# A change to a kernel

A Trainium2 kernel in Tile. Each change is traced through the code before it is run; then its result is given, and at the end why.

## The inputs

From the reference program:

~~~python
kernel_name = 'mk_cond_resid_d2_seqx_r2_6e4bb0'
_drawn_inputs = setup_inputs
def setup_inputs(seed: int=0):
    np.random.seed(seed)
    _w = jnp.asarray
    def _rec_inputs():
        import jax
        import jax.numpy as jnp
        _rk = jax.random.key(seed)
        x = -1.528e-05 + 0.9999 * jax.random.normal(jax.random.fold_in(_rk, 1), (128, 128, 512), jnp.float32)
        _lenS = 128 - jax.random.randint(jax.random.fold_in(_rk, 7), (128,), 0, max(1, 128 // 4) + 1, jnp.int32)
        _lenS2 = 128 - jax.random.randint(jax.random.fold_in(_rk, 8), (128,), 0, max(1, 128 // 4) + 1, jnp.int32)
        cond_1024 = -0.00608245 + 1.00131 * jax.random.normal(jax.random.fold_in(_rk, 11), (128, 512), jnp.float32)
        return (x, cond_1024)
    x, cond_1024 = _rec_inputs()
    def _L0_cond_setup():
        import jax, jax.numpy as jnp
        import numpy as np
        LATENT = 512
        key = jax.random.key(seed)
        k1, k2, k3, k4 = jax.random.split(key, 4)
        B, T, D = (64, 256, LATENT)
        h_t = jax.random.normal(k1, (B, D), dtype=jnp.float32)
        z = jax.random.normal(k2, (B, T, D), dtype=jnp.float32)
        bound = 1.0 / np.sqrt(2 * D)
        W = jax.random.uniform(k3, (D, 2 * D), minval=-bound, maxval=bound, dtype=jnp.float32)
        b = jax.random.uniform(k4, (D,), minval=-bound, maxval=bound, dtype=jnp.float32)
        alpha = jnp.full((D,), 0.1, dtype=jnp.float32)
        return {'h_t': h_t, 'z': z, 'W': W, 'b': b, 'alpha': alpha}
    _L0_cond_all = _L0_cond_setup()
    _L0_cond_in = {k: v for k, v in _L0_cond_all.items() if k in ('W', 'b', 'alpha')}
    del _L0_cond_all
    def _L1_cond_setup():
        import jax, jax.numpy as jnp
        import numpy as np
        N, T, D, H = (64, 256, 512, 512)
        key = jax.random.key(seed)
        k1, k2, k3, k4 = jax.random.split(key, 4)
        x = jax.random.normal(k1, (N, T, D), dtype=jnp.float32)
        h0 = jax.random.normal(k2, (N, H), dtype=jnp.float32)
        Wx = jax.random.normal(k3, (D, H), dtype=jnp.float32) / jnp.sqrt(jnp.float32(D))
        Wh = jax.random.normal(k4, (H, H), dtype=jnp.float32) / jnp.sqrt(jnp.float32(H))
        b = jnp.zeros((H,), dtype=jnp.float32)
        return {'x': x, 'h0': h0, 'Wx': Wx, 'Wh': Wh, 'b': b}
    _L1_cond_all = _L1_cond_setup()
    _L1_cond_in = {k: v for k, v in _L1_cond_all.items() if k in ('Wx', 'Wh', 'b')}
    del _L1_cond_all
    return {'x': x, 'cond_1024': cond_1024, 'L0_cond_W': _L0_cond_in['W'], 'L0_cond_b': _L0_cond_in['b'], 'L0_cond_alpha': _L0_cond_in['alpha'], 'L1_cond_Wx': _L1_cond_in['Wx'], 'L1_cond_Wh': _L1_cond_in['Wh'], 'L1_cond_b': _L1_cond_in['b']}
def setup_inputs(seed=0):
    import zlib
    import numpy as np
    out = dict(_drawn_inputs(seed))
    spreads = {'L0_cond_alpha': (0.10000000149011612, 0.6), 'L1_cond_b': (0.0, 0.1)}
    factors = {'L0_cond_b': 26.719}
    for name, (base, spread) in spreads.items():
        noise = np.random.default_rng([zlib.crc32(name.encode()), seed]).standard_normal(out[name].shape)
        drawn = base * np.exp(spread * noise) if base else spread * noise
        out[name] = jnp.asarray(drawn.astype(out[name].dtype))
    for name, factor in factors.items():
        out[name] = (out[name] * factor).astype(out[name].dtype)
    return out
~~~

## The kernel

This version passes the check below.

~~~python
from contextlib import ExitStack
import concourse.bass as bass
import concourse.tile as tile
from concourse import mybir
from concourse._compat import with_exitstack
F32 = mybir.dt.float32
AF = mybir.ActivationFunctionType
ALU = mybir.AluOpType
@with_exitstack
def kernel_body(
    ctx: ExitStack,
    tc: tile.TileContext,
    x: bass.AP,
    cond: bass.AP,
    w0: bass.AP,
    b0: bass.AP,
    alpha: bass.AP,
    wx1: bass.AP,
    wh1: bass.AP,
    b1: bass.AP,
    out: bass.AP,
):
    nc = tc.nc
    N, T, D = x.shape
    P = 128
    C = D // P
    Q = 4
    S = 32
    G = 4
    H = G // 2
    NG = T // G
    AHEAD = 2 * G
    LAG = 2 * G + 1
    assert N == P and D == Q * C * S and T % G == 0
    const = ctx.enter_context(tc.tile_pool(name="const", bufs=1))
    xpool = ctx.enter_context(tc.tile_pool(name="xpool", bufs=5))
    opool = ctx.enter_context(tc.tile_pool(name="opool", bufs=3))
    tpool = ctx.enter_context(tc.tile_pool(name="tpool", bufs=5))
    spool = ctx.enter_context(tc.tile_pool(name="spool", bufs=1))
    cpool = ctx.enter_context(tc.tile_pool(name="cpool", bufs=1))
    hpool = ctx.enter_context(tc.tile_pool(name="hpool", bufs=2))
    psum = ctx.enter_context(tc.tile_pool(name="psum", bufs=1, space=bass.MemoryType.PSUM))
    plan = []
    def at(time, fn, *args):
        plan.append((time, len(plan), fn, args))
    STATE, PRODUCT, DEEP = 3.57, 1.73, 1.56
    FLAT = ("a", 1), ("b", 0)
    def cost(layer, g):
        return PRODUCT if (layer, g) in FLAT else DEEP
    OUTER = 1, 2, 6, 5, 7, 3, 4
    def shares(t):
        g, k = divmod(t, G)
        if t <= 2 * G:
            return {
                0: [(0, 1, OUTER[6:])], 2: [(0, 2, OUTER[:2])], 3: [(0, 2, OUTER[2:4])], 4: [(0, 2, OUTER[4:6])],
                5: [(0, 2, OUTER[6:]), (1, 0, OUTER[:1])], 6: [(1, 0, OUTER[1:3])], 7: [(1, 0, OUTER[3:5])],
                8: [(1, 0, OUTER[5:])],
            }.get(t, [])
        if g == NG - 1:
            said = (
                [(1, g - 2, OUTER[4:])], [(1, g - 1, OUTER[:2])],
                [(1, g - 1, OUTER[2:4])], [(1, g - 1, OUTER[4:])],
            )[k]
        elif t >= T:
            said = [(1, NG - 1, ((1,), (2, 6), (5,), (3,), (7,), (4,))[t - T])] if t < T + 6 else []
        else:
            said = (
                [(1, g - 2, OUTER[4:])], [(0, g + 1, OUTER[:4])],
                [(0, g + 1, OUTER[4:])], [(1, g - 1, OUTER[:4])],
            )[k]
        return [x for x in said if 0 <= x[1] < NG]
    start, clock = [], 25.8
    for t in range(T + LAG + 4):
        start.append(clock)
        layers = (t < T) + (t >= LAG)
        busy = STATE * layers + (STATE if t < 2 else 0.0)
        for layer, g, which in shares(t):
            busy += cost("ab"[layer], g) * len(which)
        clock += max(busy, STATE + (3.0 if t < T else 0.7))
    x_in = {}
    x_view = x.rearrange("(a i) t (q r) -> t q i a r", i=S, q=Q)
    o_view = out.rearrange("(a i) t (q r) -> t q i a r", i=S, q=Q)
    both = (nc.sync, nc.scalar)
    def load_x(t, engines=(nc.sync,)):
        x_in[t] = xpool.tile([P, C, P], F32, tag="x", name=f"x_{t}")
        for q in range(Q):
            engines[q % len(engines)].dma_start(out=x_in[t][q * S : (q + 1) * S], in_=x_view[t, q])
    def store(t, o):
        for q in range(Q):
            engine = both[q % 2] if t == T - 1 else nc.sync
            engine.dma_start(out=o_view[t, q], in_=o[q * S : (q + 1) * S])
    w_in = {}
    def load_w0(h, name, chunks=None, engines=both):
        view = w0.rearrange("(a i) (h q r) -> h q i a r", i=S, h=2, q=Q)[h]
        if name not in w_in:
            tile_ = tpool.tile([P, C, G, P], F32, tag="T", name=f"{name}_in")
            w_in[name] = tile_.rearrange("p a m r -> p (a m) r")
        for m in (None,) if chunks is None else chunks:
            rows_ = slice(None) if m is None else slice(m, None, C)
            for q in range(Q):
                engines[q % len(engines)].dma_start(
                    out=w_in[name][q * S : (q + 1) * S, rows_], in_=view[q][:, rows_]
                )
    def load_w1(w, name):
        view = w.rearrange("(q c j) n -> q j c n", q=Q, c=C)
        tile_ = tpool.tile([P, C, G, P], F32, tag="T", name=f"{name}_in")
        w_in[name] = tile_.rearrange("p c m r -> p c (m r)")
        for q in range(Q):
            nc.sync.dma_start(out=w_in[name][q * S : (q + 1) * S], in_=view[q])
    rows = const.tile([S, 3, S], F32, tag="rows", name="rows")
    turned = const.tile([S, 3, S], F32, tag="turned", name="turned")
    per_feature = const.tile([P, 3, C], F32, tag="per_feature", name="per_feature")
    leak = const.tile([P, C], F32, tag="leak", name="leak")
    cond_in = opool.tile([P, C, P], F32, tag="o", name="cond_in")
    condT = const.tile([P, C, P], F32, tag="condT", name="condT")
    def clear_small():
        nc.gpsimd.memset(condT, 0.0)
        nc.gpsimd.memset(rows, 0.0)
    def load_small():
        for i, v in enumerate((b0, alpha, b1)):
            nc.gpsimd.dma_start(
                out=rows[: Q * C, i], in_=v.rearrange("(a j) -> a j", j=S)
            )
    def load_cond():
        cond_view = cond.rearrange("(a i) (q r) -> q i a r", i=S, q=Q)
        for q in range(Q):
            both[q % 2].dma_start(out=cond_in[q * S : (q + 1) * S], in_=cond_view[q])
    def warm_up():
        ps = [L1.state_bank(-1, half) for half in range(2)]
        for n in range(5):
            nc.tensor.matmul(
                ps[n % 2].rearrange("p m b -> p (m b)"), condT[:, 0], condT[:, 0:2].rearrange("p c b -> p (c b)"),
                start=True, stop=True,
            )
    def small_vectors():
        nc.vector.transpose(turned, rows)
        for q in range(Q):
            nc.vector.tensor_copy(
                per_feature[q * S : (q + 1) * S], turned[:, :, q * C : (q + 1) * C]
            )
        nc.vector.tensor_scalar(leak, per_feature[:, 1], -1.0, 1.0, ALU.mult, ALU.add)
    def from_natural(dst, src):
        nc.vector.transpose(
            dst.rearrange("p c (a i) -> p c a i", i=S), src.rearrange("p a (c j) -> p c a j", j=S)
        )
    def to_natural(dst, src):
        nc.vector.transpose(
            dst.rearrange("p a (c j) -> p c a j", j=S), src.rearrange("p c (a i) -> p c a i", i=S)
        )
    def transpose_w0(w_T, name, kc=slice(0, C), m=slice(0, C)):
        nc.vector.transpose(
            w_T[:, kc, m].rearrange("p x (q i) -> p x q i", i=S),
            w_in[name].rearrange("p (q m) (c j) -> p c m q j", q=Q, j=S)[:, kc, m],
        )
    def permute_w1(w_P, name, kc):
        nc.scalar.copy(
            w_P[:, kc].rearrange("p m (q j) -> p m q j", q=Q),
            w_in[name][:, kc].rearrange("p (q m j) -> p m q j", q=Q, m=C),
        )
    PAIRS = {
        "left": {1: (0, 0), 2: (0, 1), 4: (1, 1)}, "right": {1: (0, 0), 2: (1, 0), 3: (1, 1)},
    }
    SUM = {5: 0, 6: 1, 7: 2, 3: 3}
    COMBINATION = {5: 0, 6: 1, 7: 2, 4: 3}
    INNER = 1, 2, 6, 3, 7, 4, 5
    def sums(eng, out, a, which):
        one, two, op = {
            5: (lambda: a(1, 0), lambda: a(1, 1), ALU.add),
            6: (lambda: out(5), lambda: a(0, 0), ALU.subtract),
            7: (lambda: a(0, 0), lambda: a(1, 0), ALU.subtract),
            3: (lambda: a(0, 1), lambda: out(6), ALU.subtract),
        }[which]
        eng.tensor_tensor(out(which), one(), two(), op)
    def combinations(eng, out, b, which):
        one, two = {
            5: (lambda: b(0, 1), lambda: b(0, 0)),
            6: (lambda: b(1, 1), lambda: out(0)),
            7: (lambda: b(1, 1), lambda: b(0, 1)),
            4: (lambda: b(1, 0), lambda: out(1)),
        }[which]
        eng.tensor_tensor(out(COMBINATION[which]), one(), two(), ALU.subtract)
    sets = {}
    shared = {}
    def pair_of(which):
        return "56" if which in (5, 6) else "73"
    def buffer(key, kind, shape):
        if (key, kind) not in shared:
            shared[key, kind] = spool.tile(shape, F32, tag=kind, name=f"{kind}_{key[0]}_{key[1]}")
        return shared[key, kind]
    class Layer:
        def __init__(self, name, X, V):
            self.name, self.X, self.V = name, X, V
            self.kept, self.parts, self.state = {}, {}, {}
            self.w = const.tile([P, C, C, P], F32, tag=f"w{name}", name=f"w{name}")
            self.wh = const.tile([P, C, C, P], F32, tag=f"wh{name}", name=f"wh{name}")
            self.wc = const.tile([P, 4, 2, 2, P], F32, tag=f"wc{name}", name=f"wc{name}")
            self.raw = const.tile([P, 3, 4, P], F32, tag=f"wr{name}", name=f"wr{name}")
            self.nested = const.tile([P, 4, 4, P], F32, tag=f"wn{name}", name=f"wn{name}")
        def block(self, k, n):
            return self.w[:, 2 * k : 2 * k + 2, 2 * n : 2 * n + 2, :]
        def combine_weights(self, which, eng):
            combinations(eng, lambda j: self.wc[:, j], self.block, which)
        def combine_raw(self, which, eng):
            w = self.w.rearrange("p (k a) (n b) f -> p a b k n f", a=2, b=2)
            combinations(eng, lambda j: self.raw[:, 0, j], lambda a, b: w[:, a, b, 0, 0], which)
            combinations(eng, lambda j: self.raw[:, 1:3, j], lambda a, b: w[:, a, b, 1], which)
        def combine_nested(self, which, eng):
            combinations(eng, lambda j: self.nested[:, :, j], lambda a, b: self.wc[:, :, a, b], which)
        def act(self, g, i, k):
            return ring[g][:, 2 * k : 2 * k + 2, H * i : H * i + H, :]
        def sum_of(self, g, which):
            return buffer((self.name, g), "S" + pair_of(which), [P, 2, 2, H, P])[:, SUM[which] % 2]
        def add_up(self, g, which, eng):
            sums(eng, lambda j: self.sum_of(g, j), lambda i, k: self.act(g, i, k), which)
        def add_up_raw(self, g, row, which, eng):
            x = ring[g].rearrange("p (k a) (i b) n -> p b a i k n", a=2, b=2)
            if row == 0:
                out = buffer((self.name, g), "R12", [P, 2, 4, P])
                sums(eng, lambda j: out[:, :, SUM[j]], lambda b, a: x[:, b, a, 0], which)
            else:
                out = buffer((self.name, g), "R4", [P, 4, P])
                sums(eng, lambda j: out[:, SUM[j]], lambda b, a: x[:, b, a, 1, 1], which)
        def add_up_nested(self, g, pair, which, eng):
            S = shared[(self.name, g), "S" + pair]
            out = buffer((self.name, g), "N" + pair, [P, 2, 4, P])
            sums(eng, lambda j: out[:, :, SUM[j]], lambda b, a: S[:, :, a, b], which)
        def left(self, g, outer, i=None):
            if outer in SUM:
                if i is None:
                    return self.sum_of(g, outer)
                if i in SUM:
                    return shared[(self.name, g), "N" + pair_of(outer)][:, SUM[outer] % 2, SUM[i]]
                b, a = PAIRS["left"][i]
                return self.sum_of(g, outer)[:, a, b]
            row, col = PAIRS["left"][outer]
            if i is None:
                return self.act(g, row, col)
            if i in SUM:
                r = shared[(self.name, g), "R12" if row == 0 else "R4"]
                return r[:, col, SUM[i]] if row == 0 else r[:, SUM[i]]
            b, a = PAIRS["left"][i]
            return ring[g][:, 2 * col + a, 2 * row + b]
        def right(self, outer, i=None):
            if outer in COMBINATION:
                o = COMBINATION[outer]
                if i is None:
                    return self.wc[:, o]
                if i in COMBINATION:
                    return self.nested[:, o, COMBINATION[i]]
                return self.wc[(slice(None), o) + PAIRS["right"][i]]
            k, n = PAIRS["right"][outer]
            if i is None:
                return self.block(k, n)
            if i in COMBINATION:
                return self.raw[:, k + n, COMBINATION[i]]
            a, b = PAIRS["right"][i]
            return self.w[:, 2 * k + a, 2 * n + b]
        def multiply(self, g, outer, tag, first):
            if first:
                sets[tag] = psum.tile([P, 8, P], F32, tag=tag, name=f"{tag}_{self.name}_{g}_{outer}")
            if (self.name, g) in FLAT:
                ps = sets[tag][:, 0:4].rearrange("p (m h) b -> p m (h b)", m=2)
                a, w = self.left(g, outer), self.right(outer)
                for m in range(2):
                    for c in range(2):
                        nc.tensor.matmul(
                            ps[:, m], w[:, c, m, :], a[:, c],
                            start=first and m == 0 and c == 0, stop=c == 1, skip_group_check=True,
                        )
                return
            for n, i in enumerate(INNER):
                nc.tensor.matmul(
                    sets[tag][:, n], self.right(outer, i), self.left(g, outer, i),
                    start=first and n % 4 == 0, stop=True, skip_group_check=True,
                )
        def places(self, g):
            return slice(0, 4 if (self.name, g) in FLAT else 7)
        def keep(self, g, i, tag):
            self.kept[i] = spool.tile([P, 7, P], F32, tag=f"k_{i}", name=f"k{self.name}_{g}_{i}")
            n = self.places(g)
            nc.scalar.copy(self.kept[i][:, n], sets[tag][:, n])
        def part(self, g, i, half):
            if (g, i) not in self.parts:
                name = "b" if g == 1 else self.name
                self.parts[g, i] = cpool.tile(
                    [P, 2, 7, P], F32, tag=f"c{name}_{i}", name=f"c{self.name}_{g}_{i}"
                )
            return self.parts[g, i][:, half]
        def add(self, g, i, half, tag, kept):
            n = self.places(g)
            nc.vector.tensor_tensor(self.part(g, i, half)[:, n], sets[tag][:, n], self.kept[kept][:, n], ALU.add)
        def last(self, g, tag):
            n = self.places(g)
            nc.scalar.copy(self.part(g, 1, 0)[:, n], sets[tag][:, n])
        def products(self, g, which, time):
            X, V = self.X, self.V
            plan_of = {
                1: (X, True, self.keep, (g, "p1", X)),
                5: (V, True, self.keep, (g, "p5", V)),
                6: (X, False, self.keep, (g, "u2", X)),
                3: (V, False, self.add, (g, 0, 1, V, "u2")),
                7: (X, False, self.add, (g, 1, 1, X, "p5")),
                2: (V, True, self.add, (g, 0, 0, V, "p1")),
                4: (X, False, self.last, (g, X)),
            }
            for i in which:
                tag, first, fn, args = plan_of[i]
                at(time, self.multiply, g, i, tag, first)
                time += cost(self.name, g)
                at(time + 0.05, fn, *args)
            return time
        def gather(self, g, i, eng):
            c = self.parts[g, i]
            eng.tensor_tensor(c[:, :, 2:4], c[:, :, 2:4], c[:, :, 0:7:6], ALU.add)
            eng.tensor_tensor(c[:, :, 4], c[:, :, 4], c[:, :, 2], ALU.add)
        def terms(self, t, half):
            g, k = divmod(t, G)
            c = self.part(g, k // H, half)
            if (self.name, g) in FLAT:
                return (c[:, k % H : 4 : H],)
            if k % H == 0:
                return c[:, 0:3:2], c[:, 1:4:2]
            return c[:, 5:7], c[:, 4:5].broadcast_to([P, 2, P])
        def state_bank(self, t, half):
            tag = "b" if self.name == "a" and t in (1, 3) else self.name
            self.state[t, half] = psum.tile([P, 2, P], F32, tag=f"r{half}{tag}", name=f"r{half}{self.name}_{t}")
            return self.state[t, half]
        def banks(self, t, half):
            if self.name == "b" and (t, half) == (T - 1, 1):
                return [(self.state[t, half], slice(0, 1)), (L0.state[t + 1, half], slice(1, 2))]
            return [(self.state[t, half], slice(0, 2))]
        def seed(self, t, half):
            self.state_bank(t, half)
            if self.name == "b" and (t, half) == (T - 1, 1):
                L0.state_bank(t + 1, half)
            for ps, m in self.banks(t, half):
                nc.scalar.copy(ps[:, m], self.terms(t, half)[0][:, m])
        def seed_second(self, t, half):
            for ps, m in self.banks(t, half):
                for term in self.terms(t, half)[1:]:
                    nc.vector.tensor_tensor(ps[:, m], ps[:, m], term[:, m], ALU.add)
        def state_product(self, t, half, h):
            alone = (t, half) not in self.state
            ps = self.state_bank(t, half) if alone else self.state[t, half]
            order = ((0, 0), (0, 1), (1, 0), (1, 1), (0, 2), (0, 3), (1, 2), (1, 3))
            banks = self.banks(t, half)
            if len(banks) == 2:
                order = sorted(order)
            for n, (m, c) in enumerate(order):
                nc.tensor.matmul(
                    banks[m * (len(banks) - 1)][0][:, m], self.wh[:, c, 2 * half + m, :], h[t - 1][:, c],
                    start=alone and n == 0, stop=c == C - 1, skip_group_check=True,
                )
        def state_products(self, t, h):
            for c in (0, 1), (2, 3):
                for half in range(2):
                    banks = self.banks(t, half)
                    for m in range(2):
                        for n in c:
                            nc.tensor.matmul(
                                banks[m * (len(banks) - 1)][0][:, m], self.wh[:, n, 2 * half + m, :], h[t - 1][:, n],
                                start=False, stop=n == C - 1, skip_group_check=True,
                            )
        def input_product(self, t, half, blocks=(0, 1)):
            g, k = divmod(t, G)
            ps = self.state_bank(t, half) if 0 in blocks else self.state[t, half]
            for m in blocks:
                for c in range(C):
                    nc.tensor.matmul(
                        ps[:, m], self.w[:, c, 2 * half + m, :], ring[g][:, c, k],
                        start=c == 0 and m == 0, stop=False, skip_group_check=True,
                    )
    L0, L1 = Layer("a", "A", "B"), Layer("b", "B", "A")
    ring = {}
    h0, h1 = {-1: condT}, {-1: condT}
    two = (slice(0, 2), slice(2, 4))
    def prepare_x(t):
        g, k = divmod(t, G)
        if k == 0:
            ring[g] = tpool.tile([P, C, G, P], F32, tag="T", name=f"T_{g}")
        from_natural(ring[g][:, :, k, :], x_in.pop(t))
    def at_of(t):
        g, k = divmod(t, G)
        return ring[g][:, :, k]
    def gate0(t, i):
        if i == 0:
            h0[t] = hpool.tile([P, C, P], F32, tag="h0", name=f"h0_{t}")
        gate = L0.state[t, i]
        for m in range(2):
            f = 2 * i + m
            nc.scalar.activation(
                gate[:, m], gate[:, m], AF.Sigmoid, bias=per_feature[:, 0, f : f + 1]
            )
    def mix0(t, i):
        gate = L0.state.pop((t, i))
        nc.vector.tensor_tensor(gate, gate, at_of(t)[:, two[i]], ALU.mult)
        for m in range(2):
            f = 2 * i + m
            nc.vector.scalar_tensor_tensor(
                h0[t][:, f], h0[t - 1][:, f], leak[:, f : f + 1], gate[:, m], ALU.mult, ALU.add
            )
    def tanh0(t, i):
        nc.scalar.activation(h0[t][:, two[i]], h0[t][:, two[i]], AF.Tanh)
    def residual(t, h, part=slice(None), eng=None):
        (eng or nc.gpsimd).tensor_tensor(at_of(t)[:, part], at_of(t)[:, part], h[t][:, part], ALU.add)
    def tanh1(t, i):
        if i == 0:
            h1[t] = hpool.tile([P, C, P], F32, tag="h1", name=f"h1_{t}")
        banks = L1.banks(t, i)
        for m in range(2):
            f = 2 * i + m
            ps = banks[m * (len(banks) - 1)][0]
            nc.scalar.activation(h1[t][:, f], ps[:, m], AF.Tanh, bias=per_feature[:, 2, f : f + 1])
    def finish_part(t, part):
        if part.start == 0:
            x_in["o"] = opool.tile([P, C, P], F32, tag="o", name=f"o_{t}")
        residual(t, h1, part, nc.vector)
        nc.vector.transpose(
            x_in["o"].rearrange("p a (c j) -> p c a j", j=S)[:, part],
            at_of(t)[:, part].rearrange("p c (a i) -> p c a i", i=S),
        )
        if part.stop == C:
            store(t, x_in["o"])
    def finish(t):
        o = opool.tile([P, C, P], F32, tag="o", name=f"o_{t}")
        to_natural(o, at_of(t))
        store(t, o)
    at(0.0, clear_small)
    at(0.01, warm_up)
    at(0.1, load_x, 0, both)
    at(0.2, load_w0, 1, "wz", (0,))
    at(0.21, load_w0, 1, "wz", (1,), (nc.gpsimd,))
    at(0.22, load_w0, 1, "wz", (2, 3))
    at(0.3, load_x, 1, (nc.gpsimd,))
    at(0.31, load_x, 4, (nc.gpsimd,))
    at(0.4, load_x, 5, both)
    at(0.41, load_x, 6, (nc.gpsimd,))
    at(0.42, load_small)
    at(3.6, prepare_x, 0)
    at(3.7, load_x, 7, both)
    at(3.8, load_w0, 0, "wh0")
    at(4.0, load_cond)
    for m in range(C):
        at(5.2 + 1.2 * m, transpose_w0, L0.w, "wz", slice(0, C), m)
        at(6.0 + 1.2 * m, L0.input_product, 0, m // 2, (m % 2,))
    at(10.3, prepare_x, 1)
    at(10.31, load_x, 2)
    at(11.8, L0.input_product, 1, 0)
    at(13.6, L0.input_product, 1, 1)
    for t, time in ((4, 12.5), (5, 13.2), (6, 15.1), (7, 15.8)):
        at(time, prepare_x, t)
    at(12.51, load_x, 3)
    for i, time in ((5, 11.0), (6, 14.0), (7, 18.0), (4, 18.7)):
        at(time, L0.combine_weights, i, nc.vector)
    for i, time, eng in ((5, 16.5, nc.vector), (6, 17.2, nc.vector), (3, 17.9, nc.gpsimd), (7, 18.0, nc.gpsimd)):
        at(time, L0.add_up, 1, i, eng)
    L0.products(1, OUTER[:6], 15.4)
    for kc in range(C):
        at(20.5 + 0.6 * kc, transpose_w0, L0.wh, "wh0", kc)
    at(23.0, from_natural, condT, cond_in)
    at(23.01, small_vectors)
    for half in range(2):
        at(start[0] + STATE + PRODUCT + 0.1 + 1.8 * half, L0.input_product, 2, half)
        at(start[1] + STATE + 0.1 + 1.8 * half, L0.input_product, 3, half)
    at(start[0] - 1.0, prepare_x, 2)
    at(start[0] + 5.5, prepare_x, 3)
    at(start[0] - 0.5, load_w1, wx1, "wx")
    at(start[0] + 8.8, load_w1, wh1, "wh1")
    for kc in range(C):
        at(start[2] + 5.5 + 0.1 * kc, permute_w1, L1.w, "wx", kc)
        at(start[4 + kc // 2] + 5.4 + 0.1 * kc, permute_w1, L1.wh, "wh1", kc)
    for n, i in enumerate((5, 6, 7, 4)):
        at(start[0] + 0.2 + 0.01 * n, L0.combine_raw, i, nc.vector)
        at(start[0] - 5 + n, L0.combine_nested, i, nc.gpsimd)
        at(start[3] + 1.0 + 0.01 * n, L1.combine_weights, i, nc.gpsimd)
        at(start[6] + 6.0 + 0.01 * n, L1.combine_nested, i, nc.gpsimd)
        at(start[10] + 1.0 + 0.01 * n, L1.combine_raw, i, nc.gpsimd)
    for n, i in enumerate((5, 6, 3, 7)):
        at(start[0] + 9.6 + 0.1 * n, L0.add_up, 2, i, (nc.vector, nc.gpsimd)[n // 2])
        at(start[1] + 4.9 + 0.01 * n, L0.add_up_raw, 2, 0, i, nc.vector)
        at(start[1] + 6.0 + 0.01 * n, L0.add_up_nested, 2, "56", i, nc.vector)
        at(start[2] + 4.4 + 0.1 * n, L0.add_up_nested, 2, "73", i, nc.vector)
        at(start[3] + 4.4 + 0.01 * n, L0.add_up_raw, 2, 1, i, nc.vector)
        at(start[4] + 4.4 + 0.01 * n, L1.add_up, 0, i, nc.gpsimd)
    def sum_up(layer, g, outer, b, c):
        for n, i in enumerate((5, 6, 3, 7)):
            at(outer[n // 2] + 0.1 * n, layer.add_up, g, i, nc.gpsimd)
            at(b + 0.1 + 0.01 * n, layer.add_up_raw, g, 0, i, nc.vector)
            at(b + (3.3, 3.31, 5.1, 5.11)[n], layer.add_up_nested, g, "56", i, nc.vector)
            at(c + 0.1 + 0.01 * n, layer.add_up_nested, g, "73", i, nc.vector)
            at(c + (3.3, 3.31, 5.1, 5.11)[n], layer.add_up_raw, g, 1, i, nc.vector)
    for t in range(T + LAG):
        g, k = divmod(t, G)
        now = start[t]
        if AHEAD <= t + AHEAD < T:
            at(start[0] - (1.9, 1.8, 0.9, 0.8)[t] if t < G else now + 0.01, load_x, t + AHEAD)
        if t < T:
            for i in range(2):
                end = now + STATE * (1 + i) / 2
                at(now + STATE * i / 2, L0.state_product, t, i, h0)
                at(end + 0.05, gate0, t, i)
                at(end + 0.5, mix0, t, i)
                at(end + (1.845 if (t, i) == (LAG, 1) else 1.75), tanh0, t, i)
                if G <= t + 1 < T:
                    at(end + 1.85, L0.seed, t + 1, i)
                    at(now + (6.5 if t > 2 * G else 5.6), L0.seed_second, t + 1, i)
            at(end + 1.847, residual, t, h0)
            now += STATE
        if t == 1:
            now += STATE
        u = t - LAG
        if u == -1:
            for i in range(2):
                at(start[t + 1] + 0.05, L1.seed, 0, i)
                at(start[t + 1] + 1.4, L1.seed_second, 0, i)
        if u >= 0:
            for i in range(2):
                end = now + STATE * (1 + i) / 2
                if t < T + 6:
                    at(now + STATE * i / 2, L1.state_product, u, i, h1)
                elif i == 0:
                    at(now, L1.state_products, u, h1)
                    end += STATE / 4
                at(end + 0.05, tanh1, u, i)
                if u + 1 < T:
                    if (u + 1) % G:
                        copy, add = end + 0.6, end + 1.05
                    else:
                        copy, add = (start[t + 1] + 0.05, start[t + 1] + 1.4) if t + 1 < T else (end + 0.8, end + 1.2)
                    at(copy, L1.seed, u + 1, i)
                    at(add, L1.seed_second, u + 1, i)
            if u == T - 1:
                for n, part in enumerate((two[0], slice(2, 3), slice(3, 4))):
                    at(end + (-STATE / 4 + 0.5, 0.6, 0.7)[n], finish_part, u, part)
            else:
                at(end + 0.7, residual, u, h1)
                at(start[t + 1] + 6.35 if t + 1 < T else start[T] + 5.1 if t + 1 == T else end + 1.4, finish, u)
            now += STATE
        for layer, group, which in shares(t):
            now = (L0, L1)[layer].products(group, which, now)
        if t < G:
            at(start[0] + (6.2, 6.9, 8.0, 9.5)[t], prepare_x, t + AHEAD)
        elif t + AHEAD < T:
            at(start[t + 1] + 6.4, prepare_x, t + AHEAD)
        if k == G - 1 and 2 <= g + 1 < NG:
            at(start[t] - 0.9, L0.gather, g + 1, 0, nc.vector)
            at(start[t + 1] + (0.5 if g == 1 else -0.9), L0.gather, g + 1, 1, nc.vector)
        if k == 1 and 1 <= g - 2 < NG - 2:
            at(start[t] - 0.9, L1.gather, g - 2, 0, nc.vector)
            at(start[t + 1] - 0.9, L1.gather, g - 2, 1, nc.vector)
        if k == 0 and 3 <= g + 1 < NG:
            sum_up(L0, g + 1, (start[t] + 9.0, start[t + 1] + 9.0), start[t + 1], start[t + 2])
        if k == 2 and 1 <= g - 1 < NG - 2:
            sum_up(L1, g - 1, (start[t] + 9.0, start[t + 1] + 9.0), start[t + 1], start[t + 2])
    sum_up(L1, NG - 2, (start[T - G] + 5.5, start[T - G + 1] + 2.0), start[T - G + 1] + 3.2, start[T - G + 2] + 3.2)
    end = start[T - 1] + STATE + 2.0
    for n, i in enumerate((5, 6, 3, 7)):
        at(start[T - 1] + 0.1 + 0.01 * n, L1.add_up_raw, NG - 1, 0, i, nc.vector)
        at(end + 0.1 * n + 3.0 * (n // 2), L1.add_up, NG - 1, i, nc.gpsimd)
        at(start[T] + 0.1 + 0.01 * n, L1.add_up_nested, NG - 1, "56", i, nc.vector)
        at(start[T + 1] + 0.1 + 0.01 * n, L1.add_up_nested, NG - 1, "73", i, nc.vector)
        at(start[T + 2] + 0.1 + 0.01 * n, L1.add_up_raw, NG - 1, 1, i, nc.vector)
    at(start[T] - 0.4, L1.gather, NG - 2, 0, nc.vector)
    at(start[T] + 5.0, L1.gather, NG - 2, 1, nc.vector)
    at(start[T + 4] + 0.1, L1.gather, NG - 1, 0, nc.vector)
    at(start[T + 6] + 1.2, L1.gather, NG - 1, 1, nc.vector)
    with tc.manual_schedule():
        for _, _, fn, args in sorted(plan, key=lambda p: p[:2]):
            fn(*args)
_INS = [
    "x", "cond_1024", "L0_cond_W", "L0_cond_b", "L0_cond_alpha",
    "L1_cond_Wx", "L1_cond_Wh", "L1_cond_b",
]
_OUTS = [((128, 128, 512), "float32")]
def kernel(**inputs):
    import numpy as _np
    import concourse.bacc as _bacc
    import concourse.tile as _tile
    from concourse import mybir as _mybir
    from concourse.bass_utils import run_bass_kernel_spmd as _run
    nc = _bacc.Bacc("TRN2", target_bir_lowering=False, num_devices=1)
    arrays, args = {}, []
    for name in _INS:
        a = _np.ascontiguousarray(inputs[name])
        arrays[f"in_{name}_dram"] = a
        args.append(nc.dram_tensor(f"in_{name}_dram", a.shape, _mybir.dt.from_np(a.dtype), kind="ExternalInput").ap())
    for i, (shape, dtype) in enumerate(_OUTS):
        dt = _mybir.dt.from_np(_np.dtype(dtype))
        args.append(nc.dram_tensor(f"out_{i}_dram", shape, dt, kind="ExternalOutput").ap())
    with _tile.TileContext(nc) as tc:
        kernel_body(tc, *args)
    r = _run(nc, [arrays], core_ids=[0])
    got = tuple(r.results[0][f"out_{i}_dram"] for i in range(len(_OUTS)))
    return got[0]
~~~

## The check

Each version is built for the chip and then run in the instruction-level simulator with its race detector on. The run must end, and the outputs must be finite and agree with the reference within bounds. A version can fail by a data race, a semaphore race, a deadlock, NaN or inf, wrong values, a read of memory that it has not written, or a refusal by the build. The simulator fills memory that was never written with NaN and refuses most reads of bytes that still belong to an earlier tile. Tile gives a tile its slot at its first write; tiles of one tag take their slots in the order in which the code first writes them, while other ready work may be reordered; a deadlock over slots is found when the kernel is built.

## Change 1, to the kernel above

~~~diff
--- before.py
+++ after.py
@@ -523,8 +523,10 @@
                     end += STATE / 4
                 at(end + 0.05, tanh1, u, i)
                 if u + 1 < T:
-                    if (u + 1) % G:
-                        copy, add = end + 0.6, end + 1.05
+                    if t >= T + 6:
+                        copy, add = end + 0.45, end + 0.6
+                    elif (u + 1) % G:
+                        copy, add = end + 0.6, end + (1.75 if (t, i) == (T - 1, 1) else 1.05)
                     else:
                         copy, add = (start[t + 1] + 0.05, start[t + 1] + 1.4) if t + 1 < T else (end + 0.8, end + 1.2)
                     at(copy, L1.seed, u + 1, i)
~~~

### Trace

1. Diff, in order.
   - New first branch `if t >= T + 6`: `copy = end + 0.45`, `add = end + 0.6`. It touches L1 seeds for the last steps, PSUM tags `r0b`, `r1b`, `r1a`, and tiles `cb_1`.
   - The old `if` becomes `elif (u + 1) % G`, and `add` becomes `end + 1.75` when `(t, i) == (T - 1, 1)`. It touches one `L1.seed_second` call on the vector queue and the `c` tile that it reads.
   - No shape, tag or index changes. The plan is sorted by time under `manual_schedule`, so a time is a position in program order.

2. First branch, trips. T = 128 and LAG = 9, so t runs to 136. With `u + 1 < T`, only t = 134 (u = 125) and t = 135 (u = 126) enter. For i = 0, `end` = now + 1.785 + 0.8925 = now + 2.6775; for i = 1 it is now + 3.57. At t = 134: tanh1(125,0) at 2.73, seed(126,0) at 3.13, seed_second at 3.28; tanh1(125,1) at 3.62, seed(126,1) at 4.02, seed_second at 4.17. `start[135]` is now + max(3.57, 4.27) = now + 4.27.

3. Does a seed take a state bank before its reader? tanh1(u,i) at end + 0.05 precedes the seed at end + 0.45, for both halves. The product matmuls are all issued at `now`, earlier still. The bank order closes.

4. Does moving seed_second(126,1) across the matmuls matter? Before, it stood at 4.62, after `state_products` at 4.27; now it stands at 4.17, before them. The matmuls use `start=False`, and the Trainium skill's PSUM page says vector writes leave the written bits alone and matmuls add where the bit is set. Earlier state matmuls set these columns, so either order gives the same sum up to rounding.

5. Are the terms ready for seed(126,0)? It reads `parts[31, 1]`. Product 4 of group 31 is at t = 133: `last` at start[133] + 3.57 + 1.56 + 0.05 = 5.18, which is start[134] + 0.05. `L1.gather` of NG - 1, part 1 is at start[134] + 1.2, and the seed is at 3.13. Seed(127,1) also takes `r1a`, whose last L0 user at t = 127 is long past. This branch closes.

6. Second branch, the one altered trip: t = 127, i = 1, u = 118, u + 1 = 119, and 119 % 4 = 3, so the `elif` holds. `now` = start[127] + 3.57, because the L0 step comes first. `end` = start[127] + 7.14. Seed(119,1) is at 7.74; seed_second(119,1) moves from 8.19 to 8.89.

7. Is it still before its matmuls? busy = 7.14 + 3 × 1.56 = 11.82, so `state_product(119, ...)` begins at start[127] + 11.82 or later. That closes.

8. What does seed_second(119,1) read? divmod(119, 4) = (29, 3), so `c = self.part(29, 1, 1)`. Group 29 is not in FLAT; k % H = 1 gives `c[:, 5:7], c[:, 4:5].broadcast_to(...)`. The second term is a real read of the tile `cb_1_29`, tag `cb_1`, in `cpool` with `bufs=1`.

9. When does the next `cb_1` tile get its first write? For t = 127, g = NG - 1 and k = 3: `(1, g - 1, OUTER[4:])`, which is group 30 with products (7, 3, 4). Products begin at 7.14. Product 7 is `self.add, (g, 1, 1, X, "p5")`, placed at 7.14 + 1.56 + 0.05 = 8.75. Earlier shares for group 30 were 1, 2, 6 and 5, which touch only `keep` and part 0. So the add at 8.75 is the first write of `cb_1_30`.

10. Compare: the old read at 8.19 preceded 8.75; the new one at 8.89 follows it. The one slot of `cb_1` cannot pass to group 30 until every accessor of group 29's tile is done, seed_second(119,1) among them. Both are `nc.vector.tensor_tensor`, and the manual schedule keeps the vector order. The Trainium skill's PSUM page states that the vector queue is strict FIFO. The add waits for a read that stands behind it on its own queue.

11. Can another line free it? `self.parts` is keyed by (g, i), so the late read still names the old tile rather than the new one, and there is no second buffer. The cycle is independent of timing. Nothing earlier in the plan changed, so this is met first, as a slot deadlock at build. The forecast is a deadlock; a race or stale values would need the slot to be handed over, which it is not.

Verdict before the run: it deadlocks (chance of passing: 3 in 100).

### Result

The version deadlocked.

~~~text
DeadlockException: Deadlock detected!
Tile cb_30_1_15416 (needed by I-15417, InstTensorTensor from kernel.py::291) is waiting for a slot of tag 'cb_1' of pool 'cpool' (bufs=1); all of that tag's slots are held by cb_29_1_15108.
If the tiles on a line above must be live at the same time, raise bufs= for their tag or give some of them another tag.
  line 592, in kernel: with _tile.TileContext(nc) as tc:
~~~

## Trying a fix

Steps 8 to 10 found this fault. I-15417 is the add of product 7 that first writes cb_30_1_15416 at start[127] + 8.75; cb_29_1_15108 holds the one slot of cb_1 because seed_second(119, 1) reads it only at 8.89.

~~~diff
--- before.py
+++ after.py
@@ -527,5 +527,5 @@
                         copy, add = end + 0.45, end + 0.6
                     elif (u + 1) % G:
-                        copy, add = end + 0.6, end + (1.75 if (t, i) == (T - 1, 1) else 1.05)
+                        copy, add = end + 0.6, end + (1.5 if (t, i) == (T - 1, 1) else 1.05)
                     else:
                         copy, add = (start[t + 1] + 0.05, start[t + 1] + 1.4) if t + 1 < T else (end + 0.8, end + 1.2)
~~~

With 1.5 the read of part 1 of group 29 stands at start[127] + 8.64, which is 0.11 before the first write at 8.75, so the slot can pass on. It still follows its seed at 7.74 and precedes the state matmuls at 11.82 or later. The addition stays later than the 1.05 of the kernel above. The remaining risk is a fault in the untouched t >= T + 6 branch that the deadlock hid; steps 2 to 5 make one unlikely. Chance of passing: 94 in 100.

The patched version passed the check.

The run confirms that the read of part 1 of group 29 at 8.64, ahead of the write at 8.75, frees the slot; the patched version was not run on a chip. The patch cures the fault for the check and adds no order beyond the move. It gives up 0.25 of the planned delay and keeps the rest, with the `t >= T + 6` branch. No other place needs mending.

## Why change 1 failed

The deciding rule comes from the code and the message: the one slot of `cb_1` (`bufs=1`) passes on only after the last access of the tile that holds it. The Trainium skill's PSUM page gives the vector queue's strict FIFO order, and under `manual_schedule` the planned times fix the places in it. Before the change `end + 1.05` put the read at 8.19, ahead of the write.

On a chip. The build stops while the instructions are being ordered, so no program exists and nothing reaches a chip.

The trace in hindsight. The forecast was right, and by the real cause. Steps 8 to 10 decided it, and their times and group numbers agree with the code. One label is false: steps 8 and 9 write "`cb_1_29`" and "`cb_1_30`", while `name=f"c{self.name}_{g}_{i}"` gives `cb_29_1` and `cb_30_1`, as in the message. The patched version keeps `if t >= T + 6`, so the doubts weighed in steps 2 to 5 are settled for the check: the earlier seeds at t = 134 and 135, and `seed_second(126, 1)` ahead of its matmuls, pass it.

To carry over. When a planned read moves later in a manually ordered kernel, find the next first write to its tag and compare the two positions. With one slot and both instructions on one in-order queue, a read placed behind that write deadlocks.
